# A change to a kernel

A Trainium2 kernel in raw Bass. Each change is traced through the code before it is run; then its result is given, and at the end why.

## The inputs

From the reference program:

~~~python
kernel_name = 'mk_adj_preln_d2_adj_r2_aa3cb6'
~~~

The reference program's inputs, by name, type and shape:

~~~text
x: float32 [128, 128, 128]
adj: float32 [128, 128]
L0_gnn_W1: float32 [128, 128]
L0_gnn_b1: float32 [128]
L0_gnn_W2: float32 [128, 128]
L0_gnn_b2: float32 [128]
L1_gnn_Wg0: float32 [128, 128]
L1_gnn_bg0: float32 [128]
L1_gnn_Wg1: float32 [128, 128]
L1_gnn_bg1: float32 [128]
L1_gnn_Wih: float32 [4, 512, 128]
L1_gnn_Whh: float32 [4, 512, 128]
L1_gnn_bih: float32 [4, 512]
L1_gnn_bhh: float32 [4, 512]
~~~

## The kernel

This version passes the check below. Parts that the changes do not touch are left out, as marked.

~~~python
from contextlib import ExitStack
import concourse.bass as bass
from concourse import mybir
F32 = mybir.dt.float32
ALU = mybir.AluOpType
ACT = mybir.ActivationFunctionType
AX_X = mybir.AxisListType.X
N = 128
F = 16
LEAF = 16
LEVELS = 4
SPLITS = [[64], [32, 96], [16, 48, 80, 112]]
LANES = 2 * LEVELS
QR_SWEEPS = 16
DEFLATE = 8.0 * 2.0 ** -24
QR_EPS2 = (2.0 ** -24) ** 2
TINY = 1e-30
QR_PER = 88
RAYLEIGH_CLIP = 4e-5
REGULAR = 1e-12
REFINES = 2
BATCH, D = 128, 128
GB = 4
STREAMS = 4
ROUNDS = BATCH // (GB * STREAMS)
GW = GB * D
SKIPS = 4
LN_EPS = 1e-5
GATE_I, GATE_F, GATE_G, GATE_O = range(4)
TWIST = N // 2
HALF = GW // 2
CELLS = [(1, 0, 0, N // 2), (1, 0, N // 2, N // 2)] + [(p, j, 0, N // p) for p in range(2, SKIPS + 1) for j in range(p)]
class Tally:
    def __init__(self, sem, base=0):
        self.sem, self.base, self.n = sem, base, 0
    def did(self, ins):
        ins.then_inc(self.sem, 1)
        self.n += 1
        return self.n
    def last(self, eng):
        eng.wait_ge(self.sem, self.base + self.n)
def build(nc, t_in, out):
    with ExitStack() as ctx:
        def sb(name, shape, dt=F32):
            return ctx.enter_context(nc.sbuf_tensor(name, shape, dt))
        def sem(name):
            return ctx.enter_context(nc.semaphore(name))
        banks = [ctx.enter_context(nc.psum_tensor(f"bank{i}", [128, 512], F32)) for i in range(8)]
        adj = sb("adj", [N, N])
        ident = sb("ident", [N, N + 1])
# ... lines 51 to 56 left out
        A = sb("A", [N, N])
# ... lines 58 to 67 left out
        PV = sb("PV", [N, 8 * GW])
        RC = sb("RC", [N, N * LANES])
        BIG = sb("BIG", [N, 8 * GW])
# ... lines 71 to 73 left out
        U = sb("U", [N, N])
        UT = sb("UT", [N, N])
        QT = sb("QT", [N, N])
        cnt = sb("cnt", [N, F])
        XG = sb("XG", [N, F])
# ... lines 79 to 81 left out
        EV = sb("EV", [N, LEVELS, N])
# ... lines 83 to 85 left out
        X = sb("X", [N, BATCH, D])
        stats = sb("stats", [N, BATCH, 6])
        ln = sb("ln", [N, 4, BATCH])
# ... lines 89 to 93 left out
        bias = sb("bias", [N, 4 * SKIPS])
        W1, W2, Wg0, Wg1 = sb("W1", [N, D]), sb("W2", [N, D]), sb("Wg0", [N, D]), sb("Wg1", [N, D])
        b1 = sb("b1", [N, 1])
        b2B, bg0B, bg1B = sb("b2B", [N, D]), sb("bg0B", [N, D]), sb("bg1B", [N, D])
        G0 = sb("G0", [N, N])
        spare = sb("spare", [N, 16 * GW])
        w_nat = spare[:, 0:2 * SKIPS * 4 * D].rearrange("n (c p g h) -> n c p g h", c=2, p=SKIPS, g=4)
        X_CHUNKS = 4
# ... lines 102 to 105 left out
        w_turned = sem("w_turned")
        w_kept = sem("w_kept")
        small_turned = sem("small_turned")
        ln_var = sem("ln_var")
        ln_dev = sem("ln_dev")
        ln_done = sem("ln_done")
        eig_done = sem("eig_done")
        def per_stream(name):
            return [sem(f"{name}{i}") for i in range(STREAMS)]
        h_ready, agg_ready, agg_kept, hid_ready, relu_ready = map(per_stream, ("h", "agg", "aggk", "hid", "relu"))
        out_ready, out_kept, back_ready, x1_ready = map(per_stream, ("o", "ok", "back", "x1"))
        h1_ready, mix_ready, mix_kept, lin_ready, lin_kept = map(per_stream, ("h1", "mix", "mixk", "lin", "link"))
        y_ready, z_ready, z_kept, conv_ready, H_ready = map(per_stream, ("y", "z", "zk", "conv", "H"))
        gates_ready, acts_ready, cell_part, cell_ready = map(per_stream, ("gates", "acts", "cellp", "cell"))
        tanh_ready, hidden_ready, turned_ready, sum_ready = map(per_stream, ("tanh", "hidden", "turned", "sum"))
        bn_done = sem("bn_done")
        PARTS = sum(2 for _, j, _, _ in CELLS if j)
        TURNS = [(c, i) for c in range(len(CELLS)) for i in range(STREAMS)]
# ... lines 124 to 139 left out
        to_pe = sem("to_pe")
        from_pe = sem("from_pe")
# ... lines 142 to 149 left out
        STEPS = N - 1
        def live(k):
            return slice(k + 1, N)
# ... lines 153 to 160 left out
        SIG, T0, R_ = (pick[:, c, 0:1] for c in range(3))
        pieces = [BIG[:, c * GW:(c + 1) * GW] for c in range(8)] + [PV[:, c * GW:(c + 1) * GW] for c in range(8)] \
            + [spare[:, c * GW:(c + 1) * GW] for c in range(16)]
        gI, gF, gG, gO, cS, HS, tS, hS = ([pieces[STREAMS * c + i] for i in range(STREAMS)] for c in range(8))
        hs = [ahead[:, i * GW:(i + 1) * GW] for i in range(STREAMS)]
        gate_out = {GATE_I: gI, GATE_G: gG, GATE_F: gF, GATE_O: gO}
        mixS, linS, yS, zS = gF, gG, gO, cS
        def batches(v):
            return v.rearrange("p (b t) -> p b t", b=GB)
        def nodes(v):
            return v.rearrange("p (n b) -> p n b", b=GB)
        def window(v, p, j, w0, nw):
            first = w0 * p + j
            return nodes(v)[:, first:first + (nw - 1) * p + 1:p, :]
        bank = [[banks[2 * i + c % 2][:] for c in range(4)] for i in range(STREAMS)]
        def gate(i, q, T):
            return banks[2 * i + (q in (GATE_F, GATE_O))][:, HALF * (q in (GATE_G, GATE_O)):][:, 0:T]
        x_dram = t_in["x"].rearrange("b n d -> n b d")
        out_dram = out.rearrange("b n d -> n b d")
        BN_LAG = 16
        @block.sync
        def _(sp):
            sp.dma_start(adj[:], t_in["adj"]).then_inc(adj_in, 16)
            for c in range(X_CHUNKS):
                r = slice(c * BATCH // X_CHUNKS, (c + 1) * BATCH // X_CHUNKS)
                sp.dma_start(X[:, r, :], x_dram[:, r, :]).then_inc(x_in[c], 16)
            for c, name in enumerate(("L1_gnn_Wih", "L1_gnn_Whh")):
                for p in range(SKIPS):
                    sp.dma_start(w_nat[:, c, p], t_in[name][p].rearrange("(g u) h -> u g h", g=4)).then_inc(weights_in, 16)
            for t, name in ((W1, "L0_gnn_W1"), (W2, "L0_gnn_W2"), (Wg0, "L1_gnn_Wg0"), (Wg1, "L1_gnn_Wg1")):
                sp.dma_start(t[:], t_in[name]).then_inc(small_in, 16)
            for t, name in ((b2B, "L0_gnn_b2"), (bg0B, "L1_gnn_bg0"), (bg1B, "L1_gnn_bg1")):
                sp.dma_start(t[:], t_in[name].rearrange("(a d) -> a d", a=1).to_broadcast([N, D])).then_inc(small_in, 16)
            sp.dma_start(b1[:], t_in["L0_gnn_b1"].rearrange("(d a) -> d a", a=1)).then_inc(small_in, 16)
            for c, name in enumerate(("L1_gnn_bih", "L1_gnn_bhh")):
                sp.dma_start(bias_nat[:, c, :], t_in[name].rearrange("p (g u) -> (p g) u", g=4)).then_inc(small_in, 16)
            with nc.sync.Fori(0, ROUNDS) as it:
                for i in range(STREAMS):
                    b = bass.ds(it * (STREAMS * GB) + i * GB, GB)
                    sp.wait_ge(sum_ready[i], it + 1)
                    sp.dma_start(out_dram[:, b, :], X[:, b, :]).then_inc(stored, 16)
            sp.wait_ge(stored, 16 * ROUNDS * STREAMS)
        @block.gpsimd
        def _(pool):
            p = Tally(consts)
            nc.gpsimd.memset(ones[:], 1.0).then_inc(pool_s, 1)
            pool.wait_ge(pool_s, 1)
            p.did(nc.gpsimd.affine_select(out=ident[:, 0:N], in_=ones[:], compare_op=ALU.is_equal, fill=0.0,
                                          base=0, pattern=[[-1, N]], channel_multiplier=1))
# ... lines 210 to 218 left out
            p.did(nc.gpsimd.memset(sg, 1.0))
            pool.wait_ge(consts, 7)
            pool.wait_ge(leaf_ready, 1)
            S = lambda i, n=1: sg[:, i:i + n]
            PAR, NEG1, HALF, P_, OG = 0, 2, 4, 14, 18
            q = Tally(pool_q)
            def op(ins):
                q.did(ins)
                q.last(pool)
# ... lines 228 to 231 left out
            TT = nc.gpsimd.tensor_tensor
            TS = nc.gpsimd.tensor_scalar
            with nc.gpsimd.Fori(0, QR_SWEEPS) as k:
                pool.sem_clear(pool_q)
                q = Tally(pool_q)
                def op(ins):
                    q.did(ins)
                    q.last(pool)
# ... lines 240 to 292 left out
                op(TT(d16[:, LEAF - 1:LEAF], SIG, gam[:, LEAF - 1:LEAF], ALU.add))
                assert q.n == QR_PER, q.n
            nc.gpsimd.tensor_copy(S(PAR), S(PAR)).then_inc(leaf_sign, 1)
        @block.scalar
        def _(act):
            act.wait_ge(rs_in, 1)
            nc.scalar.activation(m[5][:], m[4][:], ACT.Sqrt).then_inc(rs_out, 1)
            for k in range(STEPS):
                act.wait_ge(xb_ready, k + 1)
                nc.scalar.activation(sc[:, 0:1], banks[0][:, N:N + 1], ACT.Sqrt).then_inc(sigma_ready, 1)
                act.wait_ge(sign_ready, k + 1)
                nc.scalar.activation(uB[:, k % 2, live(k)], banks[0][:, live(k)], ACT.Copy).then_inc(row_ready, 1)
                act.wait_ge(u_ready, k + 1)
                nc.scalar.activation(Um[:, k:k + 1], u_c[:], ACT.Copy).then_inc(um_kept, 1)
            for c in range(2 * SKIPS):
                act.wait_ge(w_turned, c + 1)
                nc.scalar.activation(wT[:, c // SKIPS, c % SKIPS, :], banks[c % 2][:], ACT.Copy).then_inc(w_kept, 1)
            act.wait_ge(small_turned, 1)
            nc.scalar.activation(adjT[:], banks[0][:, 0:N], ACT.Copy).then_inc(w_kept, 1)
            nc.scalar.activation(bias[:], banks[0][:, N:N + 4 * SKIPS], ACT.Copy).then_inc(w_kept, 1)
            act.wait_ge(small_turned, 2)
            nc.scalar.activation(G0[:], banks[1][:, 0:N], ACT.Copy).then_inc(w_kept, 1)
            act.wait_ge(ln_var, 1)
            nc.scalar.activation(ln[:, 2, :], ln[:, 1, :], ACT.Sqrt).then_inc(ln_dev, 1)
            act.wait_ge(rs_in, 2)
            nc.scalar.activation(sc[:, 24:28], sc[:, 20:24], ACT.Sqrt).then_inc(rs_out, 1)
            def batch(it, i, b):
                return it * (STREAMS * GB) + (i * GB + b)
            def normalize(it, i, b, done):
                at = bass.ds(batch(it, i, b), 1)
                ins = nc.scalar.activation(hs[i][:, b * D:(b + 1) * D], X[:, at, :].rearrange("p b d -> p (b d)"),
                                           ACT.Relu, bias=ln[:, 3, at], scale=ln[:, 2, at])
                if b == GB - 1:
                    ins.then_inc(done[i], 1)
            def first_layer(it, more):
                for i in range(STREAMS):
                    act.wait_ge(hid_ready[i], it + 1)
                    nc.scalar.activation(linS[i], bank[i][1], ACT.Relu, bias=b1[:, 0:1]).then_inc(relu_ready[i], 1)
                if more:
                    for i in range(STREAMS):
                        for b in range(GB):
                            normalize(it + 1, i, b, h_ready)
            act.wait_ge(ln_done, 1)
            for i in range(STREAMS):
                for b in range(GB):
                    normalize(0, i, b, h_ready)
            with nc.scalar.Fori(0, ROUNDS - 1) as it:
                first_layer(it, True)
            first_layer(ROUNDS - 1, False)
            act.wait_ge(ln_var, 2)
            nc.scalar.activation(ln[:, 2, :], ln[:, 1, :], ACT.Sqrt).then_inc(ln_dev, 1)
            act.wait_ge(ln_done, 2)
            nc.scalar.activation(act_scratch[:], ln[:, 2, 0:1], ACT.Sigmoid).then_inc(tables, 1)
            for i in range(STREAMS):
                for b in range(GB):
                    normalize(0, i, b, h1_ready)
            def gates(it, c, i, qs):
                p, j, _, nw = CELLS[c]
                T = GB * nw
                for q in qs:
                    if q == GATE_F and j == 0:
                        continue
                    at = (p - 1) * 4 + q
                    last = nc.scalar.activation(gate_out[q][i][:, 0:T], gate(i, q, T),
                                                ACT.Tanh if q == GATE_G else ACT.Sigmoid, bias=bias[:, at:at + 1])
                if q == GATE_F:
                    last.then_inc(acts_ready[i], 1)
            def cell_tanh(it, c, i):
                T = GB * CELLS[c][3]
                act.wait_ge(cell_ready[i], it * len(CELLS) + c + 1)
                nc.scalar.activation(tS[i][:, 0:T], cS[i][:, 0:T], ACT.Tanh).then_inc(tanh_ready[i], 1)
            def second_layer(it, more):
                act.wait_ge(tables, it + 1)
                nc.scalar.activation(act_scratch[:], ln[:, 2, 0:1], ACT.Sigmoid).then_inc(tables, 1)
                for i in range(STREAMS):
                    act.wait_ge(lin_kept[i], it + 1)
                    nc.scalar.activation(yS[i], linS[i], ACT.Relu).then_inc(y_ready[i], 1)
                for i in range(STREAMS):
                    act.wait_ge(conv_ready[i], it + 1)
                    nc.scalar.activation(nodes(HS[i]).rearrange("p n b -> p b n"), batches(bank[i][0]),
                                         ACT.Relu).then_inc(H_ready[i], 1)
                todo = [(i, b) for i in range(STREAMS) for b in range(GB)] if more else []
                for n, (c, i) in enumerate(TURNS):
                    act.wait_ge(gates_ready[i], it * len(CELLS) + c + 1)
                    gates(it, c, i, (GATE_I, GATE_G, GATE_F))
                    if n:
                        cell_tanh(it, *TURNS[n - 1])
                    gates(it, c, i, (GATE_O,))
                    if todo and n % 2:
                        normalize(it + 1, *todo.pop(0), h1_ready)
                cell_tanh(it, *TURNS[-1])
            with nc.scalar.Fori(0, ROUNDS - 1) as it:
                second_layer(it, True)
            second_layer(ROUNDS - 1, False)
        B = [b[:, 0:N] for b in banks]
        M = [x[:] for x in m]
        @block.tensor
        def _(pe):
            n = [0]
            def mms(*jobs):
                n[0] += 1
                pe.wait_ge(to_pe, n[0])
                for j in jobs:
                    if len(j) == 2:
                        last = nc.tensor.transpose(j[0], j[1], ident[:, 0:N])
                    else:
                        last = nc.tensor.matmul(j[0], j[1], j[2], start=True, stop=True)
                last.then_inc(from_pe, 1)
            def householder(k):
                pe.wait_ge(x_ready, k + 1)
                nc.tensor.matmul(banks[0][:, k + 1:N + 1], ident[:, N:N + 1].to_broadcast([N, N]),
                                 ident[:, k + 1:N + 1], start=True, stop=True).then_inc(xb_ready, 1)
                pe.wait_ge(u_ready, k + 1)
                pe.wait_ge(a_ready, k + 1)
                nc.tensor.matmul(banks[1][:, live(k)], u_c[:].to_broadcast([N, N]), A[:, live(k)],
                                 start=True, stop=True).then_inc(pb_ready, 1)
                nc.tensor.matmul(banks[2][:, 0:1], A[:], u_c[:], start=True, stop=True).then_inc(p_ready, 1)
            mms((B[3], ones[:], M[0]))
            mms((B[3], M[6]))
# ... lines 412 to 425 left out
            mms((B[3], M[8], M[5]))
            pe.wait_ge(weights_in, 16 * 2 * SKIPS)
            for c in range(2 * SKIPS):
                if c >= 2:
                    pe.wait_ge(w_kept, c - 1)
                for q in range(4):
                    last = nc.tensor.transpose(banks[c % 2][:, q * D:(q + 1) * D], w_nat[:, c // SKIPS, c % SKIPS, q, :],
                                               ident[:, 0:N])
                last.then_inc(w_turned, 1)
            pe.wait_ge(small_in, 16 * 10)
            pe.wait_ge(w_kept, 2 * SKIPS)
            nc.tensor.transpose(banks[0][:, 0:N], adj[:], ident[:, 0:N])
            K = 4 * SKIPS
            nc.tensor.matmul(banks[0][:, N:N + K], bias_nat[:, 0, :], ident[0:K, 0:K], start=True, stop=False)
            nc.tensor.matmul(banks[0][:, N:N + K], bias_nat[:, 1, :], ident[0:K, 0:K],
                             start=False, stop=True).then_inc(small_turned, 1)
            pe.wait_ge(w_kept, 2 * SKIPS + 2)
            nc.tensor.matmul(banks[1][:, 0:N], bg0B[:], adjT[:], start=True, stop=True).then_inc(small_turned, 1)
            for f in range(F):
                pe.wait_ge(stv, f + 1)
                ins = nc.tensor.matmul(banks[6][:, 0:1], BIG[:, f * N:(f + 1) * N], ones[:, 0:1],
                                       start=(f == 0), stop=(f == F - 1))
            ins.then_inc(from_pe, 1)
            mms((B[3], V4[:, 0, :]), (banks[6][:, 0:1], sc[:, 30:31].to_broadcast([N, N]), ones[:, 0:1]))
            mms((B[3], M[1], QT[:]), (B[4], QT[:], M[1]), (banks[5][:, 0:1], QT[:], sc[:, 31:32]))
            for r in range(REFINES):
                mms((B[3], Lap[:], U[:]))
                mms((B[4], U[:], M[0]), (B[5], U[:], U[:]))
                mms((B[6], ones[:], M[5]))
                mms((B[3], UT[:], M[5]), (B[4], M[5], UT[:]))
            mms((banks[3][:, 0:1], U[:], sc[:, 32:33]))
            mms((B[4], UT[:]))
            pe.wait_ge(eig_done, 1)
            with nc.tensor.Fori(0, ROUNDS) as it:
                for i in range(STREAMS):
                    pe.wait_ge(h_ready[i], it + 1)
                    for b in range(GB):
                        last = nc.tensor.matmul(bank[i][0][:, b * N:(b + 1) * N], hs[i][:, b * D:(b + 1) * D], U[:],
                                                start=True, stop=True)
                    last.then_inc(agg_ready[i], 1)
                for i in range(STREAMS):
                    pe.wait_ge(agg_kept[i], it + 1)
                    nc.tensor.matmul(bank[i][1], W1[:], mixS[i], start=True, stop=True).then_inc(hid_ready[i], 1)
                for i in range(STREAMS):
                    pe.wait_ge(relu_ready[i], it + 1)
                    for b in range(GB):
                        last = nc.tensor.matmul(bank[i][2][:, b * D:(b + 1) * D], linS[i][:, b * N:(b + 1) * N], W2[:],
                                                start=True, stop=True)
                    last.then_inc(out_ready[i], 1)
                for i in range(STREAMS):
                    pe.wait_ge(out_kept[i], it + 1)
                    nc.tensor.matmul(bank[i][3], UT[:], zS[i], start=True, stop=True).then_inc(back_ready[i], 1)
            def mix(it, i):
                pe.wait_ge(h1_ready[i], it + 1)
                for b in range(GB):
                    last = nc.tensor.matmul(bank[i][0][:, b * N:(b + 1) * N], hs[i][:, b * D:(b + 1) * D], adjT[:],
                                            start=True, stop=True)
                last.then_inc(mix_ready[i], 1)
            def turn_back(it, i):
                pe.wait_ge(hidden_ready[i], it * len(CELLS) + len(CELLS))
                for b in range(GB):
                    last = nc.tensor.transpose(bank[i][1][:, b * D:(b + 1) * D], nodes(HS[i])[:, :, b],
                                               ident[:, 0:N])
                last.then_inc(turned_ready[i], 1)
            def second_layer(it):
                for i in range(STREAMS):
                    pe.wait_ge(mix_kept[i], it + 1)
                    nc.tensor.matmul(bank[i][2], Wg0[:], mixS[i], start=True, stop=True).then_inc(lin_ready[i], 1)
                for i in range(STREAMS):
                    pe.wait_ge(y_ready[i], it + 1)
                    for b in range(GB):
                        last = nc.tensor.matmul(bank[i][3][:, b * D:(b + 1) * D], yS[i][:, b * N:(b + 1) * N], Wg1[:],
                                                start=True, stop=True)
                    last.then_inc(z_ready[i], 1)
                for i in range(STREAMS):
                    pe.wait_ge(z_kept[i], it + 1)
                    for b in range(GB):
                        last = nc.tensor.matmul(bank[i][0][:, b * N:(b + 1) * N], zS[i][:, b * D:(b + 1) * D], adjT[:],
                                                start=True, stop=True)
                    last.then_inc(conv_ready[i], 1)
                for c, (p, j, w0, nw) in enumerate(CELLS):
                    T = GB * nw
                    for i in range(STREAMS):
                        todo = [q for q in (GATE_I, GATE_G, GATE_F, GATE_O) if j or q != GATE_F]
                        xt = window(HS[i], p, j, w0, nw)
                        if c == 0:
                            pe.wait_ge(H_ready[i], it + 1)
                        elif j == 0:
                            pe.wait_ge(hidden_ready[i], it * len(CELLS) + c)
                        else:
                            pe.wait_ge(tanh_ready[i], it * len(CELLS) + c)
                        early = [q for q in todo if q in (GATE_I, GATE_F)]
                        for q in early:
                            last = nc.tensor.matmul(gate(i, q, T), wT[:, 0, p - 1, q * D:(q + 1) * D], xt,
                                                    start=True, stop=(j == 0))
                        if j:
                            pe.wait_ge(hidden_ready[i], it * len(CELLS) + c)
                            for q in early:
                                last = nc.tensor.matmul(gate(i, q, T), wT[:, 1, p - 1, q * D:(q + 1) * D],
                                                        hS[i][:, 0:T], start=False, stop=True)
                        for q in todo:
                            if q in early:
                                continue
                            last = nc.tensor.matmul(gate(i, q, T), wT[:, 0, p - 1, q * D:(q + 1) * D], xt,
                                                    start=True, stop=(j == 0))
                            if j:
                                last = nc.tensor.matmul(gate(i, q, T), wT[:, 1, p - 1, q * D:(q + 1) * D],
                                                        hS[i][:, 0:T], start=False, stop=True)
                        last.then_inc(gates_ready[i], 1)
# ... lines 535 to 548 left out
        def _(dve):
            t = Tally(v_)
            V = nc.vector
            asked, answered = [0], [0]
            def op(ins):
                t.did(ins)
                t.last(dve)
            def ask(ins):
                ins.then_inc(to_pe, 1)
                asked[0] += 1
                answered[0] += 1
                dve.wait_ge(from_pe, answered[0])
            def S(i, n=1):
                return sc[:, i:i + n]
            def total(dst, a, b, alu=ALU.add, junk=None):
                op(V.tensor_tensor_reduce(out=(m[9][:] if junk is None else junk), in0=a, in1=b, scale=1.0, scalar=0.0,
                                          op0=ALU.mult, op1=alu, accum_out=dst))
            I = ident[:, 0:N]
# ... lines 567 to 597 left out
            h = Tally(hv)
            def step(ins):
                h.did(ins)
                return h.n
            def x_statistics(b):
                if b % (BATCH // X_CHUNKS) == 0:
                    dve.wait_ge(x_in[b // (BATCH // X_CHUNKS)], 16)
                V.bn_stats(stats[:, b, :], X[:, b, :]).then_inc(bn_done, 1)
            def second_update(k, n_first, n_scale):
                dve.wait_ge(hv, max(n_first, n_scale))
                V.scalar_tensor_tensor(out=A[:, live(k)], in0=uB[:, k % 2, live(k)], scalar=S(NHW), in1=A[:, live(k)],
                                       op0=ALU.mult, op1=ALU.add).then_inc(a_ready, 1)
# ... lines 610 to 688 left out
            dve.wait_ge(um_kept, STEPS)
            for b in range(STEPS - BN_LAG, BATCH):
                x_statistics(b)
            dve.wait_ge(bn_done, BATCH)
            def deviations(n):
                st = stats[:].rearrange("p b s -> p s b")
                mean, var, inv, off = (ln[:, c, :] for c in range(4))
                op(V.tensor_tensor(mean, st[:, 1, :], st[:, 4, :], ALU.subtract))
                op(V.tensor_tensor(off, mean, mean, ALU.mult))
                op(V.tensor_tensor(var, st[:, 2, :], st[:, 5, :], ALU.add))
                op(V.scalar_tensor_tensor(out=var, in0=off, scalar=D / 4.0, in1=var, op0=ALU.mult, op1=ALU.add))
                op(V.tensor_tensor(mean, st[:, 1, :], st[:, 4, :], ALU.add))
                V.tensor_scalar(var, var, 1.0 / D, LN_EPS, ALU.mult, ALU.add).then_inc(ln_var, 1)
                dve.wait_ge(ln_var, n)
                dve.wait_ge(ln_dev, n)
                op(V.reciprocal(inv, inv))
                op(V.tensor_tensor(off, inv, inv, ALU.mult))
                op(V.tensor_tensor(off, off, var, ALU.mult))
                op(V.tensor_scalar(off, off, -0.5, 1.5, ALU.mult, ALU.add))
                op(V.tensor_tensor(inv, off, inv, ALU.mult))
                V.scalar_tensor_tensor(out=off, in0=mean, scalar=-0.5, in1=inv, op0=ALU.mult, op1=ALU.mult)\
                    .then_inc(ln_done, 1)
            ask(V.tensor_tensor(M[2], A[:], I, ALU.mult))
            op(V.tensor_copy(dB[:], B[3]))
            op(V.tensor_tensor(M[1], B[4], below[:, 0:N], ALU.mult))
            ask(V.tensor_tensor(M[1], M[1], hB[:], ALU.mult))
            op(V.tensor_copy(M[0], B[3]))
            op(V.tensor_copy(M[8], B[4]))
            ask(V.tensor_tensor(M[6], I, M[0], ALU.add))
            for r in range(6):
                op(V.tensor_copy(M[3], B[3]))
                ask(V.tensor_copy(M[4], B[4]))
                op(V.tensor_tensor(M[6], M[6], B[5], ALU.add))
            ask(V.tensor_tensor(M[7], M[6], hB[:], ALU.mult))
            ask(V.tensor_copy(M[5], B[3]))
            op(V.tensor_tensor(QT[:], I, B[3], ALU.add))
            deviations(1)
            LO, HI, H1, H2, LAM = 18, 19, 33, 34, 35
            op(V.scalar_tensor_tensor(out=M[0], in0=eB[:], scalar=-1.0, in1=eB[:], op0=ALU.mult, op1=ALU.max))
            op(V.tensor_copy(M[1], M[0]))
# ... lines 729 to 766 left out
            for f in range(F):
                V.tensor_scalar(BIG[:, f * N:(f + 1) * N], iota_f[:], cnt[:, f:f + 1], None, ALU.is_ge).then_inc(stv, 1)
            answered[0] += 1
            dve.wait_ge(from_pe, answered[0])
            op(V.tensor_scalar(S(LAM), banks[6][:, 0:1], 1.0, S(H1), ALU.subtract, ALU.mult))
            op(V.tensor_tensor(S(LAM), S(LAM), S(LO), ALU.add))
# ... lines 773 to 855 left out
            CC, ZZ, LF = 44, 47, 50
# ... lines 857 to 908 left out
            dve.wait_ge(w_kept, 2 * SKIPS + 3)
            def group(it, i):
                return bass.ds(it * (STREAMS * GB) + i * GB, GB)
            def statistics(it, i):
                dve.wait_ge(x1_ready[i], it + 1)
                for b in range(GB):
                    at = bass.ds(it * (STREAMS * GB) + (i * GB + b), 1)
                    V.bn_stats(stats[:, at, :].rearrange("p b s -> p (b s)"),
                               X[:, at, :].rearrange("p b d -> p (b d)")).then_inc(bn_done, 1)
            def first_layer(it, before):
                for i in range(STREAMS):
                    dve.wait_ge(agg_ready[i], it + 1)
                    V.tensor_copy(mixS[i], bank[i][0]).then_inc(agg_kept[i], 1)
                if before is not None:
                    statistics(before, 0)
                    statistics(before, 1)
                for i in range(STREAMS):
                    dve.wait_ge(out_ready[i], it + 1)
                    V.tensor_tensor(batches(zS[i]), batches(bank[i][2]), b2B[:].unsqueeze(1).to_broadcast([N, GB, D]),
                                    ALU.add).then_inc(out_kept[i], 1)
                if before is not None:
                    statistics(before, 2)
                    statistics(before, 3)
                for i in range(STREAMS):
                    dve.wait_ge(back_ready[i], it + 1)
                    V.tensor_tensor(X[:, group(it, i), :], X[:, group(it, i), :], batches(bank[i][3]),
                                    ALU.add).then_inc(x1_ready[i], 1)
            first_layer(0, None)
            with V.Fori(1, ROUNDS) as it:
                first_layer(it, it - 1)
            for i in range(STREAMS):
                statistics(ROUNDS - 1, i)
            dve.wait_ge(bn_done, 2 * BATCH)
            deviations(2)
            def cell(it, c, i):
                p, j, _, nw = CELLS[c]
                T = GB * nw
                dve.wait_ge(acts_ready[i], it * len(CELLS) + c + 1)
                if j == 0:
                    V.tensor_tensor(cS[i][:, 0:T], gI[i][:, 0:T], gG[i][:, 0:T], ALU.mult).then_inc(cell_ready[i], 1)
                    return
                parts = it * PARTS + sum(2 for _, jj, _, _ in CELLS[:c] if jj)
                V.tensor_tensor(gI[i][:, 0:T], gI[i][:, 0:T], gG[i][:, 0:T], ALU.mult).then_inc(cell_part[i], 1)
                V.tensor_tensor(gF[i][:, 0:T], gF[i][:, 0:T], cS[i][:, 0:T], ALU.mult).then_inc(cell_part[i], 1)
                dve.wait_ge(cell_part[i], parts + 2)
                V.tensor_tensor(cS[i][:, 0:T], gI[i][:, 0:T], gF[i][:, 0:T], ALU.add).then_inc(cell_ready[i], 1)
            def hidden(it, c, i):
                p, j, w0, nw = CELLS[c]
                T = GB * nw
                dve.wait_ge(tanh_ready[i], it * len(CELLS) + c + 1)
                if j < p - 1:
                    V.tensor_tensor(hS[i][:, 0:T], gO[i][:, 0:T], tS[i][:, 0:T], ALU.mult).then_inc(hidden_ready[i], 1)
                else:
                    V.tensor_tensor(window(HS[i], p, j, w0, nw), nodes(gO[i][:, 0:T]), nodes(tS[i][:, 0:T]),
                                    ALU.mult).then_inc(hidden_ready[i], 1)
            def keep_mix(it, i):
                dve.wait_ge(mix_ready[i], it + 1)
                V.tensor_copy(mixS[i], bank[i][0]).then_inc(mix_kept[i], 1)
            def residual(it, i):
                dve.wait_ge(turned_ready[i], it + 1)
                V.tensor_tensor(X[:, group(it, i), :], X[:, group(it, i), :], batches(bank[i][1]),
                                ALU.add).then_inc(sum_ready[i], 1)
            def second_layer(it):
                for i in range(STREAMS):
                    dve.wait_ge(lin_ready[i], it + 1)
                    V.tensor_tensor(batches(linS[i]), batches(bank[i][2]), G0[:].unsqueeze(1).to_broadcast([N, GB, N]),
                                    ALU.add).then_inc(lin_kept[i], 1)
                for i in range(STREAMS):
                    dve.wait_ge(z_ready[i], it + 1)
                    V.tensor_tensor(batches(zS[i]), batches(bank[i][3]), bg1B[:].unsqueeze(1).to_broadcast([N, GB, D]),
                                    ALU.add).then_inc(z_kept[i], 1)
                for n, turn in enumerate(TURNS):
                    cell(it, *turn)
                    if n:
                        hidden(it, *TURNS[n - 1])
                hidden(it, *TURNS[-1])
            for i in range(STREAMS):
                keep_mix(0, i)
            with V.Fori(0, ROUNDS - 1) as it:
                second_layer(it)
                for i in range(STREAMS):
                    keep_mix(it + 1, i)
                    residual(it, i)
            second_layer(ROUNDS - 1)
            for i in range(STREAMS):
                residual(ROUNDS - 1, i)
_INS = ['x', 'adj', 'L0_gnn_W1', 'L0_gnn_b1', 'L0_gnn_W2', 'L0_gnn_b2', 'L1_gnn_Wg0', 'L1_gnn_bg0', 'L1_gnn_Wg1',
        'L1_gnn_bg1', 'L1_gnn_Wih', 'L1_gnn_Whh', 'L1_gnn_bih', 'L1_gnn_bhh']
_OUTS = [((BATCH, N, D), 'float32')]
def kernel(**inputs):
# ... lines 999 to 1004 left out
    for name in _INS:
        a = _np.ascontiguousarray(inputs[name])
        arrays[f"in_{name}"] = a
        args[name] = nc.dram_tensor(f"in_{name}", a.shape, _mybir.dt.from_np(a.dtype), kind="ExternalInput").ap()
    o = nc.dram_tensor("out_0", _OUTS[0][0], F32, kind="ExternalOutput").ap()
# ... lines 1010 to 1013 left out
~~~

## The check

Each version is built for the chip and then run in the instruction-level simulator with its race detector on. The run must end, and the outputs must be finite and agree with the reference within bounds. A version can fail by a data race, a semaphore race, a deadlock, NaN or inf, wrong values, a read of memory that it has not written, or a refusal by the build. The simulator fills memory that was never written with NaN and refuses most reads of bytes that still belong to an earlier tile.

## Change 1, to the kernel above

~~~diff
--- before.py
+++ after.py
@@ -29,6 +29,9 @@
 GATE_I, GATE_F, GATE_G, GATE_O = range(4)
 TWIST = N // 2
 HALF = GW // 2
+GROUPS = BATCH // GB
+RING = 8
+FIRST = (ROUNDS - 1) * STREAMS * GB
 CELLS = [(1, 0, 0, N // 2), (1, 0, N // 2, N // 2)] + [(p, j, 0, N // p) for p in range(2, SKIPS + 1) for j in range(p)]
 class Tally:
     def __init__(self, sem, base=0):
@@ -106,13 +109,16 @@
         w_turned = sem("w_turned")
         w_kept = sem("w_kept")
         small_turned = sem("small_turned")
+        normed, turned_h, h_kept, first_ready, first_kept = map(sem, ("normed", "turned_h", "h_kept", "first", "firstk"))
+        ring_in = [sem(f"ring_in{c}") for c in range(RING)]
+        last_dev = sem("last_dev")
         ln_var = sem("ln_var")
         ln_dev = sem("ln_dev")
         ln_done = sem("ln_done")
         eig_done = sem("eig_done")
         def per_stream(name):
             return [sem(f"{name}{i}") for i in range(STREAMS)]
-        h_ready, agg_ready, agg_kept, hid_ready, relu_ready = map(per_stream, ("h", "agg", "aggk", "hid", "relu"))
+        hid_ready, relu_ready = map(per_stream, ("hid", "relu"))
         out_ready, out_kept, back_ready, x1_ready = map(per_stream, ("o", "ok", "back", "x1"))
         h1_ready, mix_ready, mix_kept, lin_ready, lin_kept = map(per_stream, ("h1", "mix", "mixk", "lin", "link"))
         y_ready, z_ready, z_kept, conv_ready, H_ready = map(per_stream, ("y", "z", "zk", "conv", "H"))
@@ -165,6 +171,9 @@
         hs = [ahead[:, i * GW:(i + 1) * GW] for i in range(STREAMS)]
         gate_out = {GATE_I: gI, GATE_G: gG, GATE_F: gF, GATE_O: gO}
         mixS, linS, yS, zS = gF, gG, gO, cS
+        z0S = gO
+        hT = [BIG[:, (6 + c) * GW:(7 + c) * GW] for c in range(2)]
+        ring = [spare[:, (8 + c) * GW:(9 + c) * GW] for c in range(RING)]
         def batches(v):
             return v.rearrange("p (b t) -> p b t", b=GB)
         def nodes(v):
@@ -194,6 +203,10 @@
             sp.dma_start(b1[:], t_in["L0_gnn_b1"].rearrange("(d a) -> d a", a=1)).then_inc(small_in, 16)
             for c, name in enumerate(("L1_gnn_bih", "L1_gnn_bhh")):
                 sp.dma_start(bias_nat[:, c, :], t_in[name].rearrange("p (g u) -> (p g) u", g=4)).then_inc(small_in, 16)
+            for g in range(GROUPS):
+                if g >= RING:
+                    sp.wait_ge(x1_ready[g % STREAMS], (g - RING) // STREAMS + 1)
+                sp.dma_start(batches(ring[g % RING]), x_dram[:, g * GB:(g + 1) * GB, :]).then_inc(ring_in[g % RING], 16)
             with nc.sync.Fori(0, ROUNDS) as it:
                 for i in range(STREAMS):
                     b = bass.ds(it * (STREAMS * GB) + i * GB, GB)
@@ -293,6 +306,9 @@
                 op(TT(d16[:, LEAF - 1:LEAF], SIG, gam[:, LEAF - 1:LEAF], ALU.add))
                 assert q.n == QR_PER, q.n
             nc.gpsimd.tensor_copy(S(PAR), S(PAR)).then_inc(leaf_sign, 1)
+            pool.wait_ge(ln_var, 3)
+            nc.gpsimd.tensor_tensor(ln[:, 2, FIRST:BATCH], ln[:, 1, FIRST:BATCH],
+                                    S(HALF).to_broadcast([N, BATCH - FIRST]), ALU.pow).then_inc(last_dev, 1)
         @block.scalar
         def _(act):
             act.wait_ge(rs_in, 1)
@@ -314,6 +330,27 @@
             nc.scalar.activation(G0[:], banks[1][:, 0:N], ACT.Copy).then_inc(w_kept, 1)
             act.wait_ge(ln_var, 1)
             nc.scalar.activation(ln[:, 2, :], ln[:, 1, :], ACT.Sqrt).then_inc(ln_dev, 1)
+            act.wait_ge(ln_done, 1)
+            def turn_norm(g):
+                for b in range(GB):
+                    at = slice(g * GB + b, g * GB + b + 1)
+                    ins = nc.scalar.activation(hs[g % STREAMS][:, b * D:(b + 1) * D], X[:, g * GB + b, :],
+                                               ACT.Relu, bias=ln[:, 3, at], scale=ln[:, 2, at])
+                ins.then_inc(normed, 1)
+            def turn_keep(g):
+                act.wait_ge(turned_h, g + 1)
+                nc.scalar.activation(hT[g % 2], banks[g % 2][:], ACT.Copy).then_inc(h_kept, 1)
+            def first_keep(g):
+                act.wait_ge(first_ready, g + 1)
+                nc.scalar.activation(X[:, g * GB:(g + 1) * GB, :], batches(banks[4 + g % 2][:]),
+                                     ACT.Copy).then_inc(first_kept, 1)
+            for g in range(GROUPS + 2):
+                if g < GROUPS:
+                    turn_norm(g)
+                if 1 <= g <= GROUPS:
+                    turn_keep(g - 1)
+                if g >= 2:
+                    first_keep(g - 2)
             act.wait_ge(rs_in, 2)
             nc.scalar.activation(sc[:, 24:28], sc[:, 20:24], ACT.Sqrt).then_inc(rs_out, 1)
             def batch(it, i, b):
@@ -324,23 +361,12 @@
                                            ACT.Relu, bias=ln[:, 3, at], scale=ln[:, 2, at])
                 if b == GB - 1:
                     ins.then_inc(done[i], 1)
-            def first_layer(it, more):
+            for it in range(ROUNDS):
                 for i in range(STREAMS):
                     act.wait_ge(hid_ready[i], it + 1)
-                    nc.scalar.activation(linS[i], bank[i][1], ACT.Relu, bias=b1[:, 0:1]).then_inc(relu_ready[i], 1)
-                if more:
-                    for i in range(STREAMS):
-                        for b in range(GB):
-                            normalize(it + 1, i, b, h_ready)
-            act.wait_ge(ln_done, 1)
-            for i in range(STREAMS):
-                for b in range(GB):
-                    normalize(0, i, b, h_ready)
-            with nc.scalar.Fori(0, ROUNDS - 1) as it:
-                first_layer(it, True)
-            first_layer(ROUNDS - 1, False)
+                    nc.scalar.activation(linS[i], bank[i][3 * it % 2], ACT.Relu, bias=b1[:, 0:1]).then_inc(relu_ready[i], 1)
             act.wait_ge(ln_var, 2)
-            nc.scalar.activation(ln[:, 2, :], ln[:, 1, :], ACT.Sqrt).then_inc(ln_dev, 1)
+            nc.scalar.activation(ln[:, 2, 0:FIRST], ln[:, 1, 0:FIRST], ACT.Sqrt).then_inc(ln_dev, 1)
             act.wait_ge(ln_done, 2)
             nc.scalar.activation(act_scratch[:], ln[:, 2, 0:1], ACT.Sigmoid).then_inc(tables, 1)
             for i in range(STREAMS):
@@ -372,6 +398,8 @@
                     nc.scalar.activation(nodes(HS[i]).rearrange("p n b -> p b n"), batches(bank[i][0]),
                                          ACT.Relu).then_inc(H_ready[i], 1)
                 todo = [(i, b) for i in range(STREAMS) for b in range(GB)] if more else []
+                if more:
+                    act.wait_ge(ln_done, 3)
                 for n, (c, i) in enumerate(TURNS):
                     act.wait_ge(gates_ready[i], it * len(CELLS) + c + 1)
                     gates(it, c, i, (GATE_I, GATE_G, GATE_F))
@@ -446,6 +474,28 @@
                 ins = nc.tensor.matmul(banks[6][:, 0:1], BIG[:, f * N:(f + 1) * N], ones[:, 0:1],
                                        start=(f == 0), stop=(f == F - 1))
             ins.then_inc(from_pe, 1)
+            def turn(g):
+                pe.wait_ge(normed, g + 1)
+                if g >= 2:
+                    pe.wait_ge(h_kept, g - 1)
+                for b in range(GB):
+                    last = nc.tensor.transpose(banks[g % 2][:, b * D:(b + 1) * D], hs[g % STREAMS][:, b * D:(b + 1) * D],
+                                               ident[:, 0:N])
+                last.then_inc(turned_h, 1)
+            def first_product(g):
+                pe.wait_ge(h_kept, g + 1)
+                if g >= 2:
+                    pe.wait_ge(first_kept, g - 1)
+                for b in range(GB):
+                    last = nc.tensor.matmul(banks[4 + g % 2][:, b * D:(b + 1) * D], hT[g % 2][:, b * D:(b + 1) * D], W1[:],
+                                            start=True, stop=True)
+                last.then_inc(first_ready, 1)
+            for g in range(GROUPS + 1):
+                if g < GROUPS:
+                    turn(g)
+                if g:
+                    first_product(g - 1)
+            pe.wait_ge(first_kept, GROUPS)
             mms((B[3], V4[:, 0, :]), (banks[6][:, 0:1], sc[:, 30:31].to_broadcast([N, N]), ones[:, 0:1]))
             mms((B[3], M[1], QT[:]), (B[4], QT[:], M[1]), (banks[5][:, 0:1], QT[:], sc[:, 31:32]))
             for r in range(REFINES):
@@ -456,25 +506,24 @@
             mms((banks[3][:, 0:1], U[:], sc[:, 32:33]))
             mms((B[4], UT[:]))
             pe.wait_ge(eig_done, 1)
-            with nc.tensor.Fori(0, ROUNDS) as it:
-                for i in range(STREAMS):
-                    pe.wait_ge(h_ready[i], it + 1)
+            for it in range(ROUNDS):
+                for i in range(STREAMS):
+                    g = it * STREAMS + i
                     for b in range(GB):
-                        last = nc.tensor.matmul(bank[i][0][:, b * N:(b + 1) * N], hs[i][:, b * D:(b + 1) * D], U[:],
+                        last = nc.tensor.matmul(bank[i][3 * it % 2][:, b * N:(b + 1) * N], X[:, g * GB + b, :], U[:],
                                                 start=True, stop=True)
-                    last.then_inc(agg_ready[i], 1)
-                for i in range(STREAMS):
-                    pe.wait_ge(agg_kept[i], it + 1)
-                    nc.tensor.matmul(bank[i][1], W1[:], mixS[i], start=True, stop=True).then_inc(hid_ready[i], 1)
+                    last.then_inc(hid_ready[i], 1)
                 for i in range(STREAMS):
                     pe.wait_ge(relu_ready[i], it + 1)
+                    if it:
+                        pe.wait_ge(x1_ready[i], it)
                     for b in range(GB):
-                        last = nc.tensor.matmul(bank[i][2][:, b * D:(b + 1) * D], linS[i][:, b * N:(b + 1) * N], W2[:],
-                                                start=True, stop=True)
+                        last = nc.tensor.matmul(bank[i][(3 * it + 1) % 2][:, b * D:(b + 1) * D],
+                                                linS[i][:, b * N:(b + 1) * N], W2[:], start=True, stop=True)
                     last.then_inc(out_ready[i], 1)
                 for i in range(STREAMS):
                     pe.wait_ge(out_kept[i], it + 1)
-                    nc.tensor.matmul(bank[i][3], UT[:], zS[i], start=True, stop=True).then_inc(back_ready[i], 1)
+                    nc.tensor.matmul(bank[i][(3 * it + 2) % 2], UT[:], z0S[i], start=True, stop=True).then_inc(back_ready[i], 1)
             def mix(it, i):
                 pe.wait_ge(h1_ready[i], it + 1)
                 for b in range(GB):
@@ -690,17 +739,17 @@
             for b in range(STEPS - BN_LAG, BATCH):
                 x_statistics(b)
             dve.wait_ge(bn_done, BATCH)
-            def deviations(n):
-                st = stats[:].rearrange("p b s -> p s b")
-                mean, var, inv, off = (ln[:, c, :] for c in range(4))
+            def variance(r):
+                st = stats[:].rearrange("p b s -> p s b")[:, :, r]
+                mean, var, off = ln[:, 0, r], ln[:, 1, r], ln[:, 3, r]
                 op(V.tensor_tensor(mean, st[:, 1, :], st[:, 4, :], ALU.subtract))
                 op(V.tensor_tensor(off, mean, mean, ALU.mult))
                 op(V.tensor_tensor(var, st[:, 2, :], st[:, 5, :], ALU.add))
                 op(V.scalar_tensor_tensor(out=var, in0=off, scalar=D / 4.0, in1=var, op0=ALU.mult, op1=ALU.add))
                 op(V.tensor_tensor(mean, st[:, 1, :], st[:, 4, :], ALU.add))
                 V.tensor_scalar(var, var, 1.0 / D, LN_EPS, ALU.mult, ALU.add).then_inc(ln_var, 1)
-                dve.wait_ge(ln_var, n)
-                dve.wait_ge(ln_dev, n)
+            def inverse(r):
+                mean, var, inv, off = (ln[:, c, r] for c in range(4))
                 op(V.reciprocal(inv, inv))
                 op(V.tensor_tensor(off, inv, inv, ALU.mult))
                 op(V.tensor_tensor(off, off, var, ALU.mult))
@@ -708,13 +757,20 @@
                 op(V.tensor_tensor(inv, off, inv, ALU.mult))
                 V.scalar_tensor_tensor(out=off, in0=mean, scalar=-0.5, in1=inv, op0=ALU.mult, op1=ALU.mult)\
                     .then_inc(ln_done, 1)
+            variance(slice(0, BATCH))
             ask(V.tensor_tensor(M[2], A[:], I, ALU.mult))
             op(V.tensor_copy(dB[:], B[3]))
             op(V.tensor_tensor(M[1], B[4], below[:, 0:N], ALU.mult))
             ask(V.tensor_tensor(M[1], M[1], hB[:], ALU.mult))
             op(V.tensor_copy(M[0], B[3]))
             op(V.tensor_copy(M[8], B[4]))
-            ask(V.tensor_tensor(M[6], I, M[0], ALU.add))
+            dve.wait_ge(ln_var, 1)
+            dve.wait_ge(ln_dev, 1)
+            V.tensor_tensor(M[6], I, M[0], ALU.add).then_inc(to_pe, 1)
+            inverse(slice(0, BATCH))
+            answered[0] += 1
+            asked[0] += 1
+            dve.wait_ge(from_pe, answered[0])
             for r in range(6):
                 op(V.tensor_copy(M[3], B[3]))
                 ask(V.tensor_copy(M[4], B[4]))
@@ -722,7 +778,6 @@
             ask(V.tensor_tensor(M[7], M[6], hB[:], ALU.mult))
             ask(V.tensor_copy(M[5], B[3]))
             op(V.tensor_tensor(QT[:], I, B[3], ALU.add))
-            deviations(1)
             LO, HI, H1, H2, LAM = 18, 19, 33, 34, 35
             op(V.scalar_tensor_tensor(out=M[0], in0=eB[:], scalar=-1.0, in1=eB[:], op0=ALU.mult, op1=ALU.max))
             op(V.tensor_copy(M[1], M[0]))
@@ -912,34 +967,31 @@
             def statistics(it, i):
                 dve.wait_ge(x1_ready[i], it + 1)
                 for b in range(GB):
-                    at = bass.ds(it * (STREAMS * GB) + (i * GB + b), 1)
-                    V.bn_stats(stats[:, at, :].rearrange("p b s -> p (b s)"),
-                               X[:, at, :].rearrange("p b d -> p (b d)")).then_inc(bn_done, 1)
-            def first_layer(it, before):
-                for i in range(STREAMS):
-                    dve.wait_ge(agg_ready[i], it + 1)
-                    V.tensor_copy(mixS[i], bank[i][0]).then_inc(agg_kept[i], 1)
-                if before is not None:
-                    statistics(before, 0)
-                    statistics(before, 1)
+                    at = it * (STREAMS * GB) + i * GB + b
+                    V.bn_stats(stats[:, at, :], X[:, at, :]).then_inc(bn_done, 1)
+            for it in range(ROUNDS):
+                if it:
+                    statistics(it - 1, 0)
+                    statistics(it - 1, 1)
                 for i in range(STREAMS):
                     dve.wait_ge(out_ready[i], it + 1)
-                    V.tensor_tensor(batches(zS[i]), batches(bank[i][2]), b2B[:].unsqueeze(1).to_broadcast([N, GB, D]),
-                                    ALU.add).then_inc(out_kept[i], 1)
-                if before is not None:
-                    statistics(before, 2)
-                    statistics(before, 3)
-                for i in range(STREAMS):
+                    V.tensor_tensor(batches(z0S[i]), batches(bank[i][(3 * it + 1) % 2]),
+                                    b2B[:].unsqueeze(1).to_broadcast([N, GB, D]), ALU.add).then_inc(out_kept[i], 1)
+                if it:
+                    statistics(it - 1, 2)
+                    statistics(it - 1, 3)
+                if it == ROUNDS - 1:
+                    dve.wait_ge(bn_done, BATCH + FIRST)
+                    variance(slice(0, FIRST))
+                    dve.wait_ge(ln_var, 2)
+                    dve.wait_ge(ln_dev, 2)
+                    inverse(slice(0, FIRST))
+                for i in range(STREAMS):
+                    g = it * STREAMS + i
                     dve.wait_ge(back_ready[i], it + 1)
-                    V.tensor_tensor(X[:, group(it, i), :], X[:, group(it, i), :], batches(bank[i][3]),
-                                    ALU.add).then_inc(x1_ready[i], 1)
-            first_layer(0, None)
-            with V.Fori(1, ROUNDS) as it:
-                first_layer(it, it - 1)
-            for i in range(STREAMS):
-                statistics(ROUNDS - 1, i)
-            dve.wait_ge(bn_done, 2 * BATCH)
-            deviations(2)
+                    dve.wait_ge(ring_in[g % RING], 16 * (g // RING + 1))
+                    V.tensor_tensor(X[:, g * GB:(g + 1) * GB, :], batches(ring[g % RING]),
+                                    batches(bank[i][(3 * it + 2) % 2]), ALU.add).then_inc(x1_ready[i], 1)
             def cell(it, c, i):
                 p, j, _, nw = CELLS[c]
                 T = GB * nw
@@ -984,6 +1036,12 @@
                 hidden(it, *TURNS[-1])
             for i in range(STREAMS):
                 keep_mix(0, i)
+                statistics(ROUNDS - 1, i)
+            dve.wait_ge(bn_done, 2 * BATCH)
+            variance(slice(FIRST, BATCH))
+            dve.wait_ge(ln_var, 3)
+            dve.wait_ge(last_dev, 1)
+            inverse(slice(FIRST, BATCH))
             with V.Fori(0, ROUNDS - 1) as it:
                 second_layer(it)
                 for i in range(STREAMS):
~~~

### Trace

1. The hunks, in order.
- Constants: GROUPS = 32, RING = 8, FIRST = 7·4·4 = 112.
- Semaphores: 5 + 8 + 1 added, and the 12 of h, agg and aggk removed.
- Views: z0S = gO (PV pieces 4-7), hT = BIG pieces 6-7, ring = spare pieces 8-15.
- SP: 32 ring loads before the output loop.
- Pool: a `pow` on `ln[:, 2, 112:128]` after `ln_var` 3.
- ACT: `turn_norm`, `turn_keep` and `first_keep` loop after `ln_done` 1; unrolled first layer; second Sqrt cut to 0:112; a wait on `ln_done` 3.
- PE: `turn` and `first_product` on banks 0, 1, 4, 5 after the count matmuls; unrolled first layer with alternating banks.
- DVE: `deviations` split into `variance` and `inverse`; the first inverse moved into the M[6] request; unrolled first layer; last statistics after `keep_mix(0, i)`.

2. Ring space. `w_nat` takes 2·4·4·128 = 4096 columns, spare pieces 0-7. The ring starts at piece 8, so these two are disjoint. Group 8 waits for `x1_ready[0]` ≥ 1, meaning group 0 has been consumed; group 31 waits for `x1_ready[3]` ≥ 6, which covers group 23. Group 31's reader waits for `ring_in[7]` ≥ 64, the fourth load of that slot. Each slot has its own semaphore, and one load per slot is in flight. The Trainium skill's DMA page asks for exactly that, one semaphore per in-flight slot. Printed lines show no earlier use of pieces 8-15.

3. ACT/PE turning pipeline. Can `turn_keep(g)` overwrite `hT[g % 2]` while `first_product(g - 2)` reads it? For g = 2, `turn_keep(2)` runs in trip 3, after trip 2's `first_keep(0)` waited `first_ready` ≥ 1. For g = 31, trip 31's `first_keep(29)` waited ≥ 30. Slot free. On PE, `turn(2)` waits `h_kept` ≥ 1 before writing bank 0, and `first_product(2)` waits `first_kept` ≥ 1 before bank 4. `turn_norm(4)` rewrites `hs[0]` after `turned_h` ≥ 3. No fault within the pipeline itself.

4. First layer banks. `3 * it % 2` is it % 2. Round 0: hid in bank 2i, out in 2i+1, back in 2i. Round 1: hid in 2i+1, whose previous content was released by `out_kept` before the back matmul; out goes to 2i after `pe.wait_ge(x1_ready[i], it)` with it = 1. Round 7 has the same form, with `x1_ready` ≥ 7. The product X[n,d] against U gives [d,k], the shape that the Relu with b1 wants. The order of accesses holds.

5. Pool's power. `HALF` is the local index 4 in that block, so `S(HALF)` is a [128,1] column broadcast to 16; all operands are in SBUF, which GpSimd may access. Its value is set in omitted lines.

6. The moved inverse is next. DVE now has:
`dve.wait_ge(ln_var, 1)`, `dve.wait_ge(ln_dev, 1)`, and only then `V.tensor_tensor(M[6], I, M[0], ALU.add).then_inc(to_pe, 1)`. Who gives `ln_dev` its first increment, and does that producer need this `to_pe`?

7. ACT's only first increment is the Sqrt of `ln[:, 1, :]` after `act.wait_ge(ln_var, 1)`. That variance was issued earlier on DVE, so `ln_var` arrives. But ahead of it in ACT's program stand `act.wait_ge(w_turned, c + 1)` for c = 0..7, `small_turned` 1 and `small_turned` 2. The diff leaves these in place. So `ln_dev` = 1 requires `w_turned` = 8 and `small_turned` = 2.

8. PE makes those in `last.then_inc(w_turned, 1)`, which comes after `mms((B[3], M[8], M[5]))` in PE's program. Each `mms` first does `pe.wait_ge(to_pe, n[0])`. Which DVE request answers the M[8], M[5] one? It is `ask(V.tensor_copy(M[5], B[3]))`, followed by `QT = I + B[3]`. That lies after M[6], six requests in the r loop, and M[7].

9. Counting: let K be `to_pe` before M[6]. The r loop takes it from K+1 to K+7, M[7] to K+8, M[5] to K+9. PE needs K+9 before it leaves the M[8], M[5] job. DVE stands at K, and asks for `ln_dev` 1 first.

10. Could omitted lines 412-425 escape this? They precede the printed `mms((B[3], M[8], M[5]))`, which still gates the printed transposes, and this order is untouched by the diff. No other engine is seen to increment `to_pe`; the only increments printed are DVE's own. An extra increment of `w_turned` elsewhere would break the count c + 1 of the version that passes, since ACT would copy a bank before its transposes. In that version `deviations(1)` stood after the QT line, when PE was already free to turn the weights.

11. The cycle is therefore: DVE waits for `ln_dev` 1; ACT waits for `w_turned` 1; PE waits for `to_pe` K+1; only DVE's next instruction gives K+1. Variable timing cannot help: the weights' DMA being early does not move the transposes ahead of the `mms` jobs. The skill's TensorE page allows weight loads to be pulled ahead, while matmuls stay in program order; nothing moves a transpose past an unsatisfied semaphore wait.

12. Remaining places, briefly. The round 7 split is by columns: `variance(slice(0, 112))` follows `bn_done` ≥ 240, and 128 + 7·16 = 240 agrees. The last `bn_done` wait is 256, also consistent. ACT's turning loop now stands before `act.wait_ge(rs_in, 2)`; the line that raises it is left out. Whether omitted DVE lines use BIG pieces 6-7 during the turning cannot be read here. Both lie later than the stall.

13. Weighing: the cycle in steps 7-11 holds on every schedule and occurs before the turning, the ring reads or the second normalization. Possible aliasing in omitted lines is uncertain, and the only part that could be met earlier is an early ring load over hidden spare use, for which no line speaks. The forecast is a deadlock, with DVE, ACT and PE waiting on each other at the M[6] request.

Verdict before the run: it deadlocks (chance of passing: 4 in 100).

### Result

The version deadlocked.

~~~text
DeadlockException: Deadlock detected!
simulate(): machine quiescent with 65 timeline(s) still parked — deadlock:
  core 0 I-10734: parked on SemWait { wait: SyncWait { sync_type: semaphore, id: 125, ant_name: Some("ln_dev"), wait_mode: sem_ge_imm, wait_value: Some(1), wait_reg: None }, receive_overhead_ns: 7 }
  core 0 I-1172: parked on SemWait { wait: SyncWait { sync_type: semaphore, id: 107, ant_name: Some("w_turned"), wait_mode: sem_ge_imm, wait_value: Some(1), wait_reg: None }, receive_overhead_ns: 8 }
[cut]
~~~

## Trying a fix

Steps 6 to 11 found this. In the message I-10734 is parked on `ln_dev` 1, DVE's new wait, and I-1172 on `w_turned` 1, ACT's; the rest is cut. The Sqrt must precede ACT's weight copies, which keeps the inverse in the M[6] request.

~~~diff
--- before.py
+++ after.py
@@ -321,4 +321,6 @@
                 act.wait_ge(u_ready, k + 1)
                 nc.scalar.activation(Um[:, k:k + 1], u_c[:], ACT.Copy).then_inc(um_kept, 1)
+            act.wait_ge(ln_var, 1)
+            nc.scalar.activation(ln[:, 2, :], ln[:, 1, :], ACT.Sqrt).then_inc(ln_dev, 1)
             for c in range(2 * SKIPS):
                 act.wait_ge(w_turned, c + 1)
@@ -329,6 +331,4 @@
             act.wait_ge(small_turned, 2)
             nc.scalar.activation(G0[:], banks[1][:, 0:N], ACT.Copy).then_inc(w_kept, 1)
-            act.wait_ge(ln_var, 1)
-            nc.scalar.activation(ln[:, 2, :], ln[:, 1, :], ACT.Sqrt).then_inc(ln_dev, 1)
             act.wait_ge(ln_done, 1)
             def turn_norm(g):
~~~

ACT's Sqrt now needs only `ln_var` 1, which DVE gives after `um_kept`, already complete on ACT, and before any M request. `ln_dev` 1 then arrives without PE, and the counts of `to_pe`, `ln_var` and `ln_dev` stay as they were. The remaining risk is a second fault that the stall hid: left-out uses of BIG pieces 6 and 7, of `ahead` or of the ring's part of `spare`, or the value behind `S(HALF)`. The printed order holds, so a pass is more likely. Chance of passing: 80 in 100.

The patched version passed the check.

The run confirms that the cycle is gone and that nothing behind it fails the check; the patched version was not run on a chip. The patch cures the fault and keeps the inverse in the M[6] request. "The Sqrt must precede" is too strong: moving DVE's waits and `inverse` behind the QT line would also break the cycle, without that overlap. "before any M request" is false: PE's `mms((B[3], ones[:], M[0]))` comes earlier.

## Why change 1 failed

The rule is that a wait may not stand before a request that the awaited increment needs, directly or through a third engine. Each engine runs its own stream and meets the others only through semaphores, so a chip would hang too (not run). The first kernel called `deviations(1)` after the QT line, so the request for M[5] had been answered and PE was free to turn the weights.

The trace in hindsight. The forecast before the first run was right. Steps 7 to 9 decided it. The two printed waits are DVE's and ACT's, as in steps 6 and 7; PE's own wait is not printed and follows from the code. Step 8 names the increment of `w_turned` for both counts, while `small_turned` is raised by later PE lines, behind the same `mms`. The recount gives K+9, 240 and 256, as written. Step 10 leaned on left-out lines for the absence of another source of `to_pe` or `w_turned`; the parked `w_turned` wait at 1 shows that no increment of it had arrived. Step 5 left the value of `S(HALF)` open, and step 12 left open the `rs_in` order and the use of BIG pieces 6-7. The patched version keeps all three unchanged, so they do not fail the check; that pass settles nothing about the chip.

To carry over. When a cross-engine wait is moved earlier in one engine's program, list every wait that stands before its producer on the other engine, and check that none of them needs a request the first engine issues only after the moved wait.
